# A change to a kernel

A Trainium2 kernel in Tile. Each change is traced through the code before it is run; then its result is given, and at the end why.

## The inputs

From the reference program:

~~~python
kernel_name = 'mk_seq_preln_d1_jaxref_r8_92c32f'
~~~

The reference program's inputs, by name, type and shape:

~~~text
L0_attn_x: float32 [16, 256, 128]
L0_attn_norm_w: float32 [128]
L0_attn_op_w: float32 [128, 128]
L0_attn_op_b: float32 [128]
L0_attn_f_in_w: float32 [514, 64]
L0_attn_f_conv_w: float32 [384, 4]
L0_attn_f_conv_b: float32 [384]
L0_attn_f_dt_bias: float32 [2]
L0_attn_f_A_log: float32 [2]
L0_attn_f_D: float32 [2]
L0_attn_f_gnorm_w: float32 [128]
L0_attn_f_outp_w: float32 [64, 128]
L0_attn_b_in_w: float32 [514, 64]
L0_attn_b_conv_w: float32 [384, 4]
L0_attn_b_conv_b: float32 [384]
L0_attn_b_dt_bias: float32 [2]
L0_attn_b_A_log: float32 [2]
L0_attn_b_D: float32 [2]
L0_attn_b_gnorm_w: float32 [128]
L0_attn_b_outp_w: float32 [64, 128]
L0_ffn_gate_w: float32 [64, 128]
L0_ffn_gate_bias: float32 [64]
L0_ffn_Wg: float32 [64, 88, 128]
L0_ffn_Wu: float32 [64, 88, 128]
L0_ffn_Wd: float32 [64, 128, 88]
L0_ffn_Sg: float32 [176, 128]
L0_ffn_Su: float32 [176, 128]
L0_ffn_Sd: float32 [128, 176]
~~~

## The kernel

This version passes the check below. Parts that the changes do not touch are left out, as marked.

~~~python
from contextlib import ExitStack
import concourse.bass as bass
import concourse.tile as tile
from concourse import mybir
from concourse.masks import make_identity
from concourse._compat import with_exitstack
F32 = mybir.dt.float32
F32R = mybir.dt.float32r
I32 = mybir.dt.int32
AF = mybir.ActivationFunctionType
ALU = mybir.AluOpType
AX = mybir.AxisListType
PE = mybir.EngineType.PE
SP = mybir.EngineType.SP
ACT = mybir.EngineType.Activation
P = 128
NB = 16
L = 256
H = 128
E = 64
IH = 88
HW = H + E
RW = HW + 1
EPS = 1e-5
SENT = -3.0e38
BIG = 524288.0
NTK = NB * L // 128
TPE = NTK + 1
NT = (8 * NTK + E - 1 + 3) // 4 * 4
NACC = 3
XZ = 2
NTS = 292
GROUPS = (2, 2, 2, 2, 2, 2, 2, 2)
SO = (0, 3, 6)
YO = (0, 3, 6)
OO = (0, 5, 10)
BO = (0, 1, 3)
DO = (0, 0, 0)
LO = (0, 0, 1)
LBB = 3
FS = 6
LLB = 2
NS = 3
PRE = 4
XZB = 8
BCB = 3
XQB = 6
@with_exitstack
def block_kernel(ctx: ExitStack, tc: tile.TileContext, a: dict, out: bass.AP):
    nc = tc.nc
    vec, act, pe, pool, sp = nc.vector, nc.scalar, nc.tensor, nc.gpsimd, nc.sync
    cst = ctx.enter_context(tc.tile_pool(name="cst", bufs=1))
    dr = ctx.enter_context(tc.tile_pool(name="dr", bufs=1, space=bass.MemoryType.DRAM))
    attn = ctx.enter_context(ExitStack())
    pa = attn.enter_context(tc.tile_pool(name="pa", bufs=1, space=bass.MemoryType.PSUM))
    def psa(name):
        k = {"psu": "u", "pst": "u", "psp": "p", "psb": "b", "pss": "s", "psy": "y",
             "pso": "g", "psg": "g", "psw": "s"}[name[:3]]
        return pa.tile([P, 512], F32, tag="ps" + k, name=name, bufs=2 if k == "p" else 1)
    def psm(name):
        return pa.tile([P, 512], F32, tag="psr", name=name)
    def sm(hp, shape, dt, tag, n, name, **kw):
        w = 1
        for x in shape[1:]:
            w *= x
        t = hp.tile([shape[0], w * 2 // n], dt, tag=tag, name=name, **kw)[:, 0:w]
        return t if len(shape) == 2 else t.rearrange("p (a b) -> p a b", b=shape[2])
# ... lines 68 to 86 left out
        act.activation(q, g, AF.Silu, scale=-1.0)
# ... lines 88 to 96 left out
    xp = ctx.enter_context(tc.tile_pool(name="xp", bufs=1))
    xt = {}
    def load_x(b):
        t = xp.tile([P, 2, H], F32, name=f"xt{b}")
        sp.dma_start(t, a["x"][b * L:(b + 1) * L, :].rearrange("(i p) c -> p i c", p=P))
        xt[b] = t
    for b in range(PRE):
        load_x(b)
    def norm1(p2, b0, n):
        nt = 2 * n
        mv = sm(p2, [P, nt, 2], F32, "mv", n, f"mv{b0}")
        for g in range(n):
            for i in range(2):
                st = p2.tile([P, 6], F32, tag="st", name="st", bufs=3)
                vec.bn_stats(st, xt[b0 + g][:, i, :])
                vec.bn_aggr(mv[:, g * 2 + i, :], st)
        ve = sm(p2, [P, 2, nt], F32, "ve", n, "ve")
        vec.tensor_scalar(ve[:, 0, :], mv[:, :, 1], EPS, None, ALU.add)
        vec.tensor_scalar(ve[:, 1, :], mv[:, :, 1], 1.0 + EPS, EPS * EPS, ALU.mult, ALU.add)
        sc = sm(p2, [P, 2, nt], F32, "s12", n, "s12")
        small_rsqrt(p2, sc, ve, [P, 2, nt], "ra", n)
        ms = sm(p2, [P, 2, nt], F32, "ms12", n, "ms12")
        vec.scalar_tensor_tensor(ms, sc, -1.0, mv[:, :, 0].unsqueeze(1).to_broadcast([P, 2, nt]), ALU.mult, ALU.mult)
        vec.tensor_scalar(sc[:, 0, :], sc[:, 0, :], 1.0, None, ALU.add)
        return sc[:, 0, :], sc[:, 1, :], ms[:, 0, :], ms[:, 1, :]
    p0 = ctx.enter_context(tc.tile_pool(name="p0", bufs=2))
    early = norm1(p0, 0, GROUPS[0])
    wgu = cst.tile([P, E, 176], F32, name="wgu")
    used = [0]
    def tmp(rows, *shape):
        n = 1
        for v in shape:
            n *= v
        t = wgu.rearrange("p e i -> p (e i)")[0:rows, used[0]:used[0] + n]
        used[0] += n
        if len(shape) == 1:
            return t
        ax = " ".join("abc"[:len(shape)])
        return t.rearrange(f"p ({ax}) -> p {ax}", **dict(zip("abc", shape)))
    ident = cst.tile([P, P], F32, name="ident")
    make_identity(nc, ident)
    id2 = cst.tile([P, 4, P], F32, name="id2")
# ... lines 139 to 141 left out
    WB, WA, WC = [], [], []
    prm = cst.tile([P, 16], F32, name="prm")
    act.dma_start(prm, a["prm"])
    nw, gn, da_, dd_ = prm[:, 0:2], prm[:, 2:4], prm[:, 8:12], prm[:, 12:16]
    CB = [prm[:, 4 + 2 * d:6 + 2 * d] for d in range(2)]
# ... lines 147 to 160 left out
    onesf = cst.tile([P, P], F32, name="onesf")
    pool.memset(onesf, 1.0)
    onesr = cst.tile([P, P], F32R, name="onesr")
    vec.tensor_copy(onesr, onesf)
    trin = cst.tile([P, P], F32R, name="trin")
# ... lines 166 to 170 left out
    negr = cst.tile([P, P], F32R, name="negr")
    vec.tensor_scalar(negr, onesf, -1.0, None, ALU.mult)
    uinc = cst.tile([E, E], F32, name="uinc")
# ... lines 174 to 176 left out
    iot = cst.tile([E, NT], F32, name="iot")
    pool.iota(iot, pattern=[[1, NT]], base=0, channel_multiplier=0,
              allow_small_or_imprecise_dtypes=True)
    ecol = cst.tile([E, 1], F32, name="ecol")
    pool.iota(ecol, pattern=[[0, 1]], base=0, channel_multiplier=1, allow_small_or_imprecise_dtypes=True)
    e63 = cst.tile([E, 1], F32, name="e63")
    vec.tensor_scalar(e63, ecol, float(E - 1), None, ALU.is_equal)
    erow = cst.tile([1, E], F32, name="erow")
    pool.iota(erow, pattern=[[1, E]], base=0, channel_multiplier=0, allow_small_or_imprecise_dtypes=True)
    crow = cst.tile([1, E], F32R, name="crow")
    vec.tensor_scalar(crow, erow, float(TPE * P), float(P), ALU.mult, ALU.add)
    zero = cst.tile([P, RW], F32, name="zero")
    pool.memset(zero, 0.0)
    pool.iota(zero[:, HW:RW].bitcast(I32), pattern=[[0, 1]], base=0, channel_multiplier=1)
    trow = cst.tile([P, NTK], I32, name="trow")
    pool.iota(trow, pattern=[[P, NTK]], base=P, channel_multiplier=1)
    hr = cst.tile([E, 388], F32R, name="hr")
    vec.tensor_copy(hr, hf)
    vec.tensor_tensor(hr[32:64, :], hf[32:64, :], hr[32:64, :].bitcast(F32), ALU.subtract)
    BR = [hr[:, 0:130], hr[:, 130:260]]
    OB = hr[:, 260:388]
    for d in range(2):
        wi, cw = wi2[:, d, :], cw2[:, d]
        wb = cst.tile([P, 514], F32, name=f"wb{d}")
        wa = cst.tile([P, 384], F32, name=f"wa{d}")
# ... lines 202 to 211 left out
        ps = psa(f"pswc{d}")
        pe.matmul(ps[:, 0:P], ow2[:, d, :], op2[:, d, :], start=True, stop=True)
        wc = cst.tile([P, P], F32, name=f"wc{d}")
        vec.tensor_scalar(wc, ps[:, 0:P], gn[:, d:d + 1], None, ALU.mult)
        WC.append(wc)
    nA = cst.tile([P, 4], F32, name="nA")
# ... lines 218 to 228 left out
    p1 = attn.enter_context(tc.tile_pool(name="p1", bufs=1))
    p2 = attn.enter_context(tc.tile_pool(name="p2", bufs=2))
    SB = [[cst.tile([P, 260], F32, name=f"sb{d}_{k}") for k in range(NS)] for d in range(2)]
# ... lines 232 to 234 left out
    wgate = cst.tile([P, E], F32, name="wgate")
    gbias = cst.tile([P, E], F32, name="gbias")
    wsh = cst.tile([P, 352], F32, name="wsh")
    hT = cst.tile([P, NTK, P], F32, name="hT")
    zac = cst.tile([P, H], F32, name="zac")
    wsd = cst.tile([IH, 2, H], F32, name="wsd")
    wd = cst.tile([IH, E, H], F32, name="wd")
    DA = dr.tile([8 * NB, P], F32, name="da")
    XD = dr.tile([E * TPE + 1, P, RW], F32, name="xd")
    AC = [dr.tile([(NTK + 1) * P, H], F32, name=f"ac{i}") for i in range(NACC)]
    def load_ffn(i, after):
        def hold(t):
            vec.tensor_copy(t, after[0:t.shape[0], :])
        if i == 0:
            sp.dma_start(wgate, a["gatew"])
            sp.dma_start(gbias, a["gateb"].partition_broadcast(P))
        elif i == -1:
            sp.dma_start(XD[E * TPE], zero)
            for q in range(4):
                sp.dma_start(XD[0:E * TPE].rearrange("(e t) p h -> t p e h", t=TPE)[0, :, q * 16:(q + 1) * 16],
                             zero.unsqueeze(1).to_broadcast([P, 16, RW]))
        elif i < 9:
            q = i - 1
            hold(wgu[:, q * 8, 0:1])
            sp.dma_start(wgu[:, q * 8:(q + 1) * 8, :], a["wgu"][:, q * 8:(q + 1) * 8, :])
        elif i < 13:
            q = i - 9
            hold(wd[:, q * 16, 0:1])
            sp.dma_start(wd[:, q * 16:(q + 1) * 16, :], a["wd"][:, q * 16:(q + 1) * 16, :])
        elif i < 13 + NACC:
            q = i - 13
            if q == 0:
                hold(wsh[:, 0:1])
                sp.dma_start(wsh, a["wsh"])
                sp.dma_start(wsd, a["wsd"])
                hold(zac[:, 0:1])
                vec.memset(zac, 0.0)
            sp.dma_start(AC[q][0:P, :], zac)
            for n0 in (0, NTK // 2):
                n1 = n0 + NTK // 2
                sp.dma_start(AC[q][P * (n0 + 1):P * (n1 + 1), :].rearrange("(n p) h -> p n h", p=P),
                             zac.unsqueeze(1).to_broadcast([P, NTK // 2, H]))
    U, T = {}, {}
    def st_norm(b, g, stats):
        s1, s2, ms1, ms2 = stats
        xn = p2.tile([P, 2, 2, 2, 64], F32, tag="xn", name=f"xn{b}", bufs=1)
        for i in range(2):
            c = g * 2 + i
            xi = xt[b][:, i, :].rearrange("p (d c) -> p d c", d=2)
            act.activation(xn[:, i], xi.unsqueeze(2).to_broadcast([P, 2, 2, 64]), AF.Identity,
                           scale=s2[:, c:c + 1], bias=ms2[:, c:c + 1])
            act.activation(xt[b][:, i, :], xt[b][:, i, :], AF.Identity, scale=s1[:, c:c + 1], bias=ms1[:, c:c + 1])
        T[b] = {"xn": xn}
    def st_u(b, d):
        xn = T[b]["xn"]
        S = SB[d][b % NS]
        psu = psa(f"psu{b}{d}")
        for i in range(2):
            pe.transpose(psu[:, i * P:(i + 1) * P], xn[:, i, d].rearrange("p k c -> p (k c)"), ident)
        for k in range(2):
            h0 = 64 * k
            sh = 4 - k
            dst = S[h0:h0 + 64, sh:sh + L]
            s_ = psu[h0:h0 + 64, 0:L]
            if d == 1:
                s_ = s_[:, ::-1]
            act.copy(dst, s_)
        U[b, d] = {"S": S}
    def st_p(b, d, dtr):
        u = U[b, d]
        S = u["S"]
        xz = p2.tile([P, 2, 256], F32, tag="xz", name=f"xz{b}{d}", bufs=XZB)
        for i in range(2):
            psp = psa(f"psp{b}{d}{i}")
            t0 = 3 + i * P
            pe.matmul(psp[:, 0:258], S[:, t0:t0 + P], WB[d][:, 0:258], start=True, stop=False)
            pe.matmul(psp[:, 0:130], onesr[0:64, :], BR[d], start=False, stop=False)
            pe.matmul(psp[:, 2:130], S[:, t0 - 2:t0 - 2 + P], WA[d][:, 0:128], start=False, stop=True)
            act.copy(dtr.rearrange("p (b d h i) -> p b d h i", i=2, d=2, h=2)[:, pos[b], d, :, i], psp[:, 0:2])
            act.activation(xz[:, i, :], psp[:, 2:258], AF.Silu)
        u["xz"] = xz
    def st_bc(b, d):
        u = U[b, d]
        S = u["S"]
        psb = psa(f"psb{b}{d}")
        for k, t in ((0, "bt"), (1, "ct")):
            o = p2.tile([P, L], F32, tag=t, name=f"{t}{b}{d}", bufs=BCB)
            pe.matmul(psb[:, k * L:(k + 1) * L], WB[d][:, 258 + k * 128:386 + k * 128], S[:, 3:3 + L],
                      start=True, stop=False)
            pe.matmul(psb[:, k * L:(k + 1) * L], WA[d][:, 128 + k * 128:256 + k * 128], S[:, 1:1 + L],
                      start=False, stop=True)
            u[t] = o
        for k, t in ((0, "bt"), (1, "ct")):
            act.activation(u[t], psb[:, k * L:(k + 1) * L], AF.Silu, bias=CB[d][:, k:k + 1])
    def st_dt(dtr, n):
        c = 8 * n
        shp = [P, c]
        av = sm(p2, shp, F32, "av", n, "av")
        vec.scalar_tensor_tensor(av, dtr, -1.0, dtr, ALU.mult, ALU.max)
        s = exp_neg(p2, None, av, shp, "ea", n)
        zz = sm(p2, shp, F32, "zz", n, "zz")
        vec.tensor_scalar(zz, s, -1.0, 2.0, ALU.mult, ALU.add)
        vec.reciprocal(zz, zz)
        vec.tensor_tensor(zz, zz, s, ALU.mult)
        ww = sm(p2, shp, F32, "ww", n, "ww")
        vec.tensor_tensor(ww, zz, zz, ALU.mult)
        po = sm(p2, shp, F32, "po", n, "po")
        vec.tensor_scalar(po, ww, 1.0 / 15, None, ALU.mult)
        for o in (13, 11, 9, 7, 5, 3):
            vec.scalar_tensor_tensor(po, po, 1.0 / o, ww, ALU.add, ALU.mult)
        vec.scalar_tensor_tensor(po, po, 1.0, zz, ALU.add, ALU.mult)
        dt = sm(p2, shp, F32, "dt", n, "dt", bufs=3)
        vec.tensor_scalar(dt, dtr, 0.0, None, ALU.max)
        vec.scalar_tensor_tensor(dt, po, 2.0, dt, ALU.mult, ALU.add)
        a2 = sm(p2, shp, F32, "a2", n, "a2")
        vec.tensor_tensor(a2.rearrange("p (b k i) -> p b k i", k=4, i=2), dt.rearrange("p (b k i) -> p b k i", k=4, i=2),
                          nA.unsqueeze(1).unsqueeze(3).to_broadcast([P, n, 4, 2]), ALU.mult)
        dA = sm(p2, shp, F32, "dA", n, "dA")
        exp_neg(p2, dA, a2, shp, "eb", n)
        vec.memset(dA[0:1, :].rearrange("p (m i) -> p m i", i=2)[:, :, 0], 0.0)
        return dA, dt
    def st_dat(b0, n, dA, dt):
        c = 8 * n
        pst = psa(f"pst{b0}")
        pe.transpose(pst[0:c, 0:P], dA, ident)
        dAT = p2.tile([16, P], F32, tag="dAT", name="dAT")[0:c, :]
        act.copy(dAT, pst[0:c, 0:P])
        sp.dma_start(DA[8 * b0:8 * b0 + c, :], dAT)
        ssq = sm(p2, [P, 4 * n], F32, "ssq", n, "ssq", bufs=3)
        for b in range(b0, b0 + n):
            T[b]["dt"] = dt
            T[b]["ssq"] = ssq[:, (b - b0) * 4:(b - b0) * 4 + 4]
        T[b0]["ssqg"] = ssq
    def st_lb(b, d):
        t = p2.tile([P, 512], F32, tag="lb", name=f"lb{b}{d}", bufs=LBB)
        r0 = 8 * b + 4 * d
        sp.dma_start(t, DA[r0:r0 + 4, :].rearrange("m t -> (m t)").partition_broadcast(P))
        U[b, d]["lb"] = t
    def st_scan(b, d):
        lb = U[b, d]["lb"]
        LL = p2.tile([P, 768], F32, tag="LL", name=f"LL{b}{d}", bufs=LLB)
        vec.tensor_tensor_scan(LL[:, 0:512], lb, id2.rearrange("p a b -> p (a b)"), 0.0, ALU.mult, ALU.add)
        for h in range(2):
            vec.tensor_tensor_scan(LL[:, 512 + h * P:512 + h * P + P], lb[:, h * 256 + P:h * 256 + 256], ident, 0.0,
                                   ALU.mult, ALU.add)
        U[b, d]["L"] = LL
    def st_m(b, d):
        u = U[b, d]
        bt, ct, LL, dt, xz = u["bt"], u["ct"], u["L"], T[b]["dt"], u["xz"]
        pss = psa(f"pss{b}{d}")
        pe.matmul(pss[:, 0:256], bt[:, 0:P], ct, start=True, stop=True)
        pe.matmul(pss[:, 256:384], bt[:, P:2 * P], ct[:, P:2 * P], start=True, stop=True)
        xd = p2.tile([P, 2, P], F32, tag="xdt", name=f"xd{b}{d}")
        for h in range(2):
            for i in range(2):
                c = pos[b] * 8 + d * 4 + h * 2 + i
                act.activation(xd[:, i, h * 64:(h + 1) * 64], xz[:, i, h * 64:(h + 1) * 64], AF.Copy, scale=dt[:, c:c + 1])
        u["xd"] = xd
        for o, w, q in ((0, 256, 0), (512, 128, 256)):
            L = LL[:, o:o + 2 * w].rearrange("p (h t) -> p h t", h=2)
            vec.tensor_tensor(L, pss[:, q:q + w].unsqueeze(1).to_broadcast([P, 2, w]), L, ALU.mult)
    def st_y(b, d):
        u = U[b, d]
        xz, xd, M, ssq = u["xz"], u["xd"], u["L"], T[b]["ssq"]
        psy = psa(f"psy{b}{d}")
        for h in range(2):
            hs = slice(h * 64, (h + 1) * 64)
            y0 = psy[:, h * 64:h * 64 + 64]
            y1 = psy[:, 128 + h * 64:128 + h * 64 + 64]
            pe.matmul(y0, M[:, h * 256:h * 256 + P], xd[:, 0, hs], start=True, stop=True)
            pe.matmul(y1, M[:, h * 256 + P:h * 256 + 256], xd[:, 0, hs], start=True, stop=False)
            pe.matmul(y1, M[:, 512 + h * P:512 + h * P + P], xd[:, 1, hs], start=False, stop=True)
        yi = psy[:, 0:256].rearrange("p (i c) -> p i c", i=2)
        for h in range(2):
            hs = slice(h * 64, (h + 1) * 64)
            vec.scalar_tensor_tensor(xz[:, :, hs], xz[:, :, hs], dd_[:, 2 * d + h:2 * d + h + 1], yi[:, :, hs],
                                     ALU.mult, ALU.add)
        gt = xz[:, :, 128:256]
        vec.tensor_tensor(gt, xz[:, :, 0:128], gt, ALU.mult)
        for i in range(2):
            c = d * 2 + i
            act.activation(xz[:, i, 0:128], gt[:, i, :], AF.Square, accum_out=ssq[:, c:c + 1])
    def st_rg(b0, n):
        vr = sm(p2, [P, 4 * n], F32, "vr", n, "vr")
        vec.tensor_scalar(vr, T[b0]["ssqg"], 1.0 / 128, EPS, ALU.mult, ALU.add)
        rg = sm(p2, [P, 4 * n], F32, "rg", n, "rg")
        small_rsqrt(p2, rg, vr, [P, 4 * n], "rg", n)
        for g in range(n):
            for d in range(2):
                gt = U[b0 + g, d]["xz"][:, :, 128:256]
                for i in range(2):
                    c = g * 4 + d * 2 + i
                    act.activation(gt[:, i, :], gt[:, i, :], AF.Copy, scale=rg[:, c:c + 1])
    def st_gt(b):
        T[b]["gT"] = []
        for d in range(2):
            gt = U[b, d]["xz"][:, :, 128:256]
            psg = psa(f"psg{b}{d}")
            for i in range(2):
                pe.transpose(psg[:, i * P:(i + 1) * P], gt[:, i, :], ident)
            gT = p2.tile([P, L], F32, tag=f"gT{d}", name=f"gT{b}{d}")
            s_ = psg[:, 0:L]
            if d == 1:
                s_ = s_[:, ::-1]
            act.copy(gT, s_)
            T[b]["gT"].append(gT)
    def st_o(b, g, mv2):
        gTs = T[b]["gT"]
        pso = psa(f"pso{b}")
        for i in range(2):
            o = pso[:, i * P:(i + 1) * P]
            pe.matmul(o, onesr[0:64, :], OB, start=True, stop=False)
            pe.matmul(o, gTs[0][:, i * P:(i + 1) * P], WC[0], start=False, stop=False)
            pe.matmul(o, gTs[1][:, i * P:(i + 1) * P], WC[1], start=False, stop=True)
        vec.tensor_tensor(xt[b], pso[:, 0:256].rearrange("p (i c) -> p i c", i=2), xt[b], ALU.add)
        for i in range(2):
            st = p2.tile([P, 6], F32, tag="st2", name="st2")
            vec.bn_stats(st, xt[b][:, i, :])
            vec.bn_aggr(mv2[:, g * 2 + i, :], st)
    def route(b0, n, state, mv2):
        nt, k0 = 2 * n, 2 * b0
        ve2 = sm(p2, [P, nt], F32, "ve2", n, "ve2")
        vec.tensor_scalar(ve2, mv2[:, :, 1], EPS, None, ALU.add)
        s3 = sm(p2, [P, nt], F32, "s3", n, "s3")
        small_rsqrt(p2, s3, ve2, [P, nt], "rc", n)
        ms3 = sm(p2, [P, nt], F32, "ms3", n, "ms3")
        vec.scalar_tensor_tensor(ms3, mv2[:, :, 0], -1.0, s3, ALU.mult, ALU.mult)
        hn = p2.tile([P, 4, RW], F32, tag="hn", name=f"hn{b0}", bufs=3)[:, 0:nt, :]
        vec.tensor_copy(hn[:, :, HW].bitcast(I32), trow[:, k0:k0 + nt])
        msk = p2.tile([P, 4, E], F32R, tag="msk", name=f"msk{b0}")[:, 0:nt, :]
        sc = p2.tile([P, 4, E], F32, tag="sc", name="sc", bufs=1)[:, 0:nt, :]
        psh = psm(f"psh{b0}")
        for g in range(n):
            for i in range(2):
                q = g * 2 + i
                act.activation(hn[:, q, 0:H], xt[b0 + g][:, i, :], AF.Identity, scale=s3[:, q:q + 1],
                               bias=ms3[:, q:q + 1])
                pe.transpose(psh[:, q * P:(q + 1) * P], hn[:, q, 0:H], ident)
        act.copy(hT[:, k0:k0 + nt, :], psh[:, 0:nt * P].rearrange("p (q s) -> p q s", q=nt))
        yield
        psl = psm(f"psl{b0}")
        for q in range(nt):
            pe.matmul(psl[:, q * E:(q + 1) * E], hT[:, k0 + q, :], wgate, start=True, stop=True)
        n8 = nt * 8
        act.activation(sc, psl[:, 0:nt * E].rearrange("p (q e) -> p q e", q=nt), AF.Sigmoid)
        ch = p2.tile([P, 4, E], F32, tag="ch", name="ch", bufs=1)[:, 0:nt, :]
        vec.tensor_tensor(ch, sc, gbias.unsqueeze(1).to_broadcast([P, nt, E]), ALU.add)
        c8 = ch.rearrange("p n (g e) -> p (n g) e", e=8)
        hi4 = sm(p1, [P, n8, 4], F32, "hi4", n, "hi4")
        lo4 = sm(p1, [P, n8, 4], F32, "lo4", n, "lo4")
        vec.tensor_tensor(hi4, c8[:, :, 0:4], c8[:, :, 4:8], ALU.max)
        vec.tensor_tensor(lo4, c8[:, :, 0:4], c8[:, :, 4:8], ALU.min)
        w = 4
        while w > 1:
            w //= 2
            h_ = sm(p1, [P, n8, w], F32, f"h_{w}", n, "h_")
            m_ = sm(p1, [P, n8, w], F32, f"m_{w}", n, "m_")
            l_ = sm(p1, [P, n8, w], F32, f"l_{w}", n, "l_")
            vec.tensor_tensor(h_, hi4[:, :, 0:w], hi4[:, :, w:2 * w], ALU.max)
            vec.tensor_tensor(m_, hi4[:, :, 0:w], hi4[:, :, w:2 * w], ALU.min)
            vec.tensor_tensor(l_, lo4[:, :, 0:w], lo4[:, :, w:2 * w], ALU.max)
            vec.tensor_tensor(l_, l_, m_, ALU.max)
            hi4, lo4 = h_, l_
        gsx = sm(p2, [P, nt, 12], F32, "gsx", n, "gsx")
# ... lines 499 to 501 left out
        yield
        m8 = sm(p2, [P, nt, 8], F32, "m8", n, "m8")
        for q in range(nt):
            vec.max(m8[:, q, :], gsx[:, q, 0:8])
        vec.memset(m8[:, :, 4:8], -SENT)
        gr = sm(p2, [P, nt, 12], F32, "gr", n, "gr")
# ... lines 508 to 515 left out
        rp = p2.tile([P, 4, E], F32, tag="rp", name="rp", bufs=1)[:, 0:nt, :]
        for q in range(nt):
            vec.max(t8[:, q, :], mk[:, q, :])
            vec.match_replace(rp[:, q, :], t8[:, q, :], mk[:, q, :], SENT)
        vec.tensor_scalar(msk, rp, -1.0e38, None, ALU.is_lt)
# ... lines 521 to 523 left out
        vec.tensor_scalar(smv, smv, 1e-20, None, ALU.add)
        vec.reciprocal(smv, smv)
        vec.scalar_tensor_tensor(hn[:, :, H:HW], sc, 2.5, smv.unsqueeze(2).to_broadcast([P, nt, E]),
                                 ALU.mult, ALU.mult)
        yield
        psk = psm(f"psk{b0}")
        for q in range(nt):
            o = psk[:, q * E:(q + 1) * E]
            pe.matmul(o, negr[0:1, :], crow, start=True, stop=False)
            pe.matmul(o, trin, msk[:, q, :], start=False, stop=(k0 + q == 0))
            cur = p2.tile([P, E], F32R, tag="cum", name=f"cum{k0 + q}", bufs=4)
            if k0 + q == 0:
                vec.tensor_copy(cur, msk[:, q, :].bitcast(F32))
            else:
                pe.matmul(o, negr, state[-1], start=False, stop=True)
                vec.tensor_tensor(cur, state[-1].bitcast(F32), msk[:, q, :].bitcast(F32), ALU.add)
            state.append(cur)
        key = p2.tile([P, 4, E], F32, tag="key", name=f"key{k0}")[:, 0:nt, :]
        vec.scalar_tensor_tensor(key, psk[:, 0:nt * E].rearrange("p (n e) -> p n e", e=E), BIG,
                                 msk.bitcast(F32), ALU.add, ALU.mult)
        k8 = sm(p2, [P, nt, 8], F32, "k8", n, "k8")
        for q in range(nt):
            vec.max(k8[:, q, :], key[:, q, :])
        idx = sm(p2, [P, nt, 8], I32, "idx", n, "idx")
        vec.tensor_scalar(idx, k8, -1.0, BIG, ALU.mult, ALU.add)
        xrows = XD.rearrange("t p h -> (t p) h")
        for q in range(nt):
            for j in range(8):
                ins = pool.indirect_dma_start(
                    out=xrows, out_offset=bass.IndirectOffsetOnAxis(ap=idx[:, q, j:j + 1], axis=0),
                    in_=hn[:, q, :], in_offset=None)
                ins = getattr(ins, "ins", ins)
                tc.declare_no_dep(ins, group="x", reason="slots of distinct (token, expert) pairs differ")
                tc.add_to_no_dep_group("x", ins)
        yield
    def tables(cum):
        pst = psm("psc")
        pe.matmul(pst[0:E, 0:2], cum, onesr[:, 0:2], start=True, stop=True)
        cnt = p1.tile([E, 1], F32, tag="cnt", name="cnt")
        vec.tensor_copy(cnt, pst[0:E, 0:1])
        ti = p1.tile([E, 1], I32, tag="ti", name="ti")
        vec.tensor_scalar(ti, cnt, 127.0, None, ALU.add)
        vec.tensor_scalar(ti, ti, 7, None, ALU.arith_shift_right)
        tf = p1.tile([E, 1], F32, tag="tf", name="tf")
        vec.tensor_copy(tf, ti)
        pse = psm("psf")
        pe.matmul(pse[0:E, 0:1], uinc, tf, start=True, stop=True)
        en = p1.tile([E, 1], F32, tag="en", name="en")
        vec.tensor_copy(en, pse[0:E, 0:1])
        st_ = p1.tile([E, 1], F32, tag="st_", name="st_")
        vec.tensor_tensor(st_, en, tf, ALU.subtract)
        cf = p1.tile([E, 2], F32, tag="cf", name="cf")
        vec.scalar_tensor_tensor(cf[:, 0:1], ecol, float(TPE * P), cnt, ALU.mult, ALU.add)
        vec.scalar_tensor_tensor(cf[:, 0:1], en, -float(P), cf[:, 0:1], ALU.mult, ALU.add)
        vec.tensor_scalar(cf[:, 0:1], cf[:, 0:1], float(P), None, ALU.add)
        vec.scalar_tensor_tensor(cf[:, 1:2], e63, float(E * TPE * P), cf[:, 0:1], ALU.mult, ALU.subtract)
        ge0 = p2.tile([P, 512], F32, tag="lb", name="ge0", bufs=LBB)[0:E, 0:NT]
        vec.tensor_scalar(ge0, iot, st_, None, ALU.is_ge)
        ge1 = p2.tile([P, 512], F32, tag="lb", name="ge1", bufs=LBB)[0:E, 0:NT]
        vec.tensor_scalar(ge1, iot, en, None, ALU.is_ge)
        psx = psm("psx0")
        pe.matmul(psx[0:1, 0:NT], onesf[0:E, 0:1], ge1, start=True, stop=True)
        eid = cst.tile([1, NT], I32, name="eid")
        vec.tensor_scalar(eid, psx[0:1, 0:NT], float(E - 1), None, ALU.min)
        psx = psm("psx1")
        pe.matmul(psx[0:1, 0:NT], cf[:, 0:1], ge0, start=True, stop=False)
        pe.matmul(psx[0:1, 0:NT], cf[:, 1:2], ge1, start=False, stop=True)
        rf = p2.tile([P, 768], F32, tag="LL", name="rf", bufs=LLB)[0:1, 0:NT]
        vec.scalar_tensor_tensor(rf, iot[0:1, :], float(P), psx[0:1, 0:NT], ALU.mult, ALU.add)
        rx = cst.tile([1, NT], I32, name="rx")
        vec.tensor_scalar(rx, rf, float(E * TPE * P), None, ALU.min)
        return eid, rx
    def regs(ap, eng, hi):
        _, v = nc.values_load_multi_w_load_instructions(
            ap, engines=[eng], min_val=0, max_val=hi,
            skip_runtime_bounds_check_because="counts and clamps keep it inside")
        return v
    def experts(eid, rx):
        xrows = XD.rearrange("t p h -> (t p) h")
        S = {}
        def load(j):
            if (j - S["j0"]) % 8 == 0:
                S["x"] = regs(rx[0:1, j:min(j + 8, S["j1"])], SP, E * TPE * P)
            xq = p3.tile([P, 4, RW], F32, tag="xq", name=f"xq{j}", bufs=XQB)
            for q in range(4):
                sp.dma_start(xq[:, q, :], xrows[bass.ds(S["x"][(j - S["j0"]) % 8 + q], P), :])
            S["xq", j] = xq
        def tx(j):
            xq = S["xq", j]
            psx = pb.tile([P, 512], F32, tag="px", name=f"px{j}")
            for q in range(4):
                pe.transpose(psx[:, q * P:(q + 1) * P], xq[:, q, 0:H], ident)
            xT = p3.tile([P, 4, P], F32, tag="xT", name=f"xT{j}")
            act.copy(xT, psx.rearrange("p (q s) -> p q s", q=4))
            S["xT", j] = xT
        def gu(j, h):
# ... lines 620 to 623 left out
            psg = pb.tile([P, 512], F32, tag="pg", name=f"pg{j}_{h}")
# ... lines 625 to 628 left out
            hh = p3.tile([P, 2, IH], F32, tag="hh", name=f"hh{j}_{h}", bufs=4)
# ... lines 630 to 632 left out
        def th(j):
            pst = pb.tile([P, 512], F32, tag="pt", name=f"pt{j}")
            for h in range(2):
                for q in range(2):
                    pe.transpose(pst[0:IH, (2 * h + q) * P:(2 * h + q + 1) * P], S["hh", j, h][:, q, :], ident)
            hT = p3.tile([IH, 4, P], F32, tag="hTe", name=f"hTe{j}")
            vec.tensor_copy(hT, pst[0:IH, :].rearrange("p (q s) -> p q s", q=4))
            S["hT", j] = hT
        def down(j):
# ... lines 642 to 644 left out
            psy = pb.tile([P, 512], F32, tag="py", name=f"py{j}")
# ... lines 646 to 648 left out
            yq = p3.tile([P, 4, H], F32, tag="yq", name=f"yq{j}", bufs=3)
# ... lines 650 to 657 left out
        def shared(b, step):
            if step == 0:
                S["sT"] = p3.tile([IH, 4, P], F32, tag="sT", name=f"sT{b}")
            if step < 2:
                i = step
                psg = pb.tile([P, 512], F32, tag="pg", name=f"psg{b}{i}")
                pe.matmul(psg[:, 0:352], hT[:, 2 * b + i, :], wsh, start=True, stop=True)
                sg = p3.tile([P, 176], F32, tag="sg", name=f"sg{b}{i}")
# ... lines 666 to 668 left out
            elif step == 2:
                pst = pb.tile([P, 512], F32, tag="pt", name=f"pst{b}")
# ... lines 671 to 675 left out
            else:
                psy = pb.tile([P, 512], F32, tag="py", name=f"psy{b}")
# ... lines 678 to 704 left out
        _, more = nc.values_load_multi_w_load_instructions(
            rx[0:1, NTS:NTS + 1], min_val=0, max_val=E * TPE * P,
            skip_runtime_bounds_check_because="counts and clamps keep it inside")
        with tc.If(more[0] < E * TPE * P):
            tiles(NTS, NT)
    def total():
        for n0 in range(0, NTK, 4):
            ts = []
            for i in range(NACC):
                t = p3.tile([P, 4, H], F32, tag=f"fs{i}", name=f"fs{i}_{n0}", bufs=3)
                (sp, act)[i % 2].dma_start(
                    t, AC[i][P * (n0 + 1):P * (n0 + 5), :].rearrange("(n p) h -> p n h", p=P))
                ts.append(t)
            for i in range(1, NACC):
                vec.tensor_tensor(ts[0], ts[0], ts[i], ALU.add)
            for g in range(2):
                vec.tensor_tensor(ts[0][:, 2 * g:2 * g + 2, :], ts[0][:, 2 * g:2 * g + 2, :], xt[n0 // 2 + g], ALU.add)
            sp.dma_start(out[P * n0:P * (n0 + 4), :].rearrange("(n p) h -> p n h", p=P), ts[0])
    cums = []
    pend = []
    def run(queue, n):
        for _ in range(n):
            while queue:
                try:
                    next(queue[0])
                    break
                except StopIteration:
                    queue.pop(0)
    def side():
        run(pend, 1)
    first, pos, gn, gix = [], {}, {}, {}
    for i, n in enumerate(GROUPS):
        first.append(sum(GROUPS[:i]))
        for b in range(first[i], first[i] + n):
            pos[b], gn[b], gix[b] = b - first[i], n, i
    at = {}
    def plan(name, item, step):
        step = max(step, at.get((name, "last"), 0))
        at[name, "last"] = step
        at.setdefault((name, step), []).append(item)
    for i, n in enumerate(GROUPS):
        u0, u1 = 2 * first[i], 2 * (first[i] + n)
        for u in range(u0, u1):
            bd = (u // 2, u % 2)
            plan("p", bd, u)
            plan("bc", bd, u + BO[n])
            plan("scan", bd, max(u + SO[n], at.get(("scan", "last"), -1) + 1))
            plan("y", bd, max(u + YO[n], at.get(("y", "last"), -1) + 1))
        plan("norm", i, u0 - 2)
        plan("dt", i, u1 - 1)
        plan("dat", i, u1 - 1 + DO[n])
        y1 = at["y", "last"]
        plan("rg", i, y1)
        for b in range(first[i], first[i] + n):
            for d in range(2):
                plan("lb", (b, d), u1 - 1 + DO[n] + LO[n] + (2 * pos[b] + d) * (n > 1))
        for b in range(first[i], first[i] + n):
            plan("gt", b, max(u0 + OO[n], y1 + 1) + pos[b])
            plan("o", b, max(u0 + OO[n], y1 + 1) + pos[b] + (n > 1))
    end = max(t for _, t in at if t != "last")
    stats, mvs, dtrs, dts = {}, {}, {}, {}
    loaded = PRE
    units = []
    for k in range(-2, end + 1):
        def todo(name):
            return at.get((name, k), [])
        for i in todo("norm"):
            while loaded < min(first[i] + GROUPS[i] + PRE, NB):
                load_x(loaded)
                loaded += 1
            stats[i] = norm1(p2, first[i], GROUPS[i]) if i else early
            n = GROUPS[i]
            mvs[i] = p2.tile([P, 4, 2], F32, tag="mv2", name=f"mv2{i}", bufs=6)[:, 0:2 * n, :]
            dtrs[i] = p2.tile([P, 16], F32, tag="dtr", name=f"dtr{i}", bufs=3)[:, 0:8 * n]
        if k == 0:
            load_ffn(0, None)
        elif k == XZ:
            load_ffn(-1, None)
        elif k >= FS:
            load_ffn(k - FS + 1, U[units[-1]]["xz"][:, 0, 0:1])
        for b in todo("gt"):
            st_gt(b)
        side()
        for b, d in todo("scan"):
            st_scan(b, d)
            st_m(b, d)
        side()
        for b in todo("o"):
            st_o(b, pos[b], mvs[gix[b]])
            if pos[b] == gn[b] - 1:
                pend.append(route(first[gix[b]], gn[b], cums, mvs[gix[b]]))
        side()
        for b, d in todo("p"):
            if d == 0:
                st_norm(b, pos[b], stats[gix[b]])
            st_u(b, d)
            st_p(b, d, dtrs[gix[b]])
            units.append((b, d))
        side()
        for b, d in todo("y"):
            st_y(b, d)
        for i in todo("rg"):
            st_rg(first[i], GROUPS[i])
        side()
        for b, d in todo("bc"):
            st_bc(b, d)
        for i in todo("dt"):
            dts[i] = st_dt(dtrs[i], GROUPS[i])
        for i in todo("dat"):
            st_dat(first[i], GROUPS[i], *dts[i])
        for b, d in todo("lb"):
            st_lb(b, d)
        side()
    while pend:
        run(pend, 1)
    tabs = tables(cums[-1])
    attn.close()
    pb = ctx.enter_context(tc.tile_pool(name="pb", bufs=2, space=bass.MemoryType.PSUM))
    p3 = ctx.enter_context(tc.tile_pool(name="p3", bufs=2))
    experts(*tabs)
    total()
def _layout(inp):
    import numpy as np
    def g(n):
        return np.asarray(inp[n])
    A = "L0_attn_"
    F = "L0_ffn_"
    r = {"x": g(A + "x").reshape(NB * L, H)}
    nw = g(A + "norm_w")
    prm = [np.concatenate([nw[d * 64:(d + 1) * 64]] * 2)[:, None] for d in range(2)]
# ... lines 835 to 848 left out
    rows = []
# ... lines 850 to 861 left out
def kernel(**inputs):
# ... lines 863 to 867 left out
    arrays, aps = {}, {}
    for name, v in _layout(inputs).items():
        arrays[f"in_{name}_dram"] = v
        aps[name] = nc.dram_tensor(f"in_{name}_dram", v.shape, _mybir.dt.from_np(v.dtype), kind="ExternalInput").ap()
    out = nc.dram_tensor("out_0_dram", (NB * L, H), F32, kind="ExternalOutput").ap()
# ... lines 873 to 877 left out
~~~

## The check

Each version is built for the chip and then run in the instruction-level simulator with its race detector on. The run must end, and the outputs must be finite and agree with the reference within bounds. A version can fail by a data race, a semaphore race, a deadlock, NaN or inf, wrong values, a read of memory that it has not written, or a refusal by the build. The simulator fills memory that was never written with NaN and refuses most reads of bytes that still belong to an earlier tile. Tile gives a tile its slot at its first write; tiles of one tag take their slots in the order in which the code first writes them, while other ready work may be reordered; a deadlock over slots is found when the kernel is built.

## Change 1, to the kernel above

~~~diff
--- before.py
+++ after.py
@@ -1,4 +1,5 @@
 from contextlib import ExitStack
+from functools import partial
 import concourse.bass as bass
 import concourse.tile as tile
 from concourse import mybir
@@ -13,6 +14,7 @@
 PE = mybir.EngineType.PE
 SP = mybir.EngineType.SP
 ACT = mybir.EngineType.Activation
+DVE = mybir.EngineType.DVE
 P = 128
 NB = 16
 L = 256
@@ -28,7 +30,8 @@
 TPE = NTK + 1
 NT = (8 * NTK + E - 1 + 3) // 4 * 4
 NACC = 3
-XZ = 2
+XZ = 0
+MS = {PE, ACT, DVE}
 NTS = 292
 GROUPS = (2, 2, 2, 2, 2, 2, 2, 2)
 SO = (0, 3, 6)
@@ -38,17 +41,223 @@
 DO = (0, 0, 0)
 LO = (0, 0, 1)
 LBB = 3
-FS = 6
+FS = 1
 LLB = 2
 NS = 3
 PRE = 4
 XZB = 8
 BCB = 3
 XQB = 6
+class Order:
+    LAT = {("PE", "PE"): 0.0, ("DVE", "DVE"): 0.13, ("Activation", "Activation"): 0.14,
+           ("DVE", "Activation"): 0.13, ("Activation", "DVE"): 0.14,
+           ("PE", "DVE"): 0.2, ("PE", "Activation"): 0.2}
+    def __init__(self, nc):
+        self.ops, self.on = [], True
+        self.acc, self.tags, self.inst = {}, {}, {}
+        self.banks, self.uses, self.wait = {}, {}, {}
+        self.prio = 0
+    def engine(self, name, real):
+        return _Engine(self, name, real)
+    @staticmethod
+    def region(ap):
+        lo = hi = 0
+        dims = [list(x) for x in ap.ap]
+        off = ap.offset
+        if str(ap.space).endswith(bass.MemoryType.DRAM):
+            for st, n in dims:
+                lo, hi = lo + min(0, st * (n - 1)), hi + max(0, st * (n - 1))
+            return 0, 1, off + lo, off + hi + 1
+        if str(ap.space).endswith(bass.MemoryType.PSUM):
+            return 0, 1, 0, 1
+        ps = 1
+        for x in ap.tensor.shape[1:]:
+            ps *= x
+        for st, n in dims[1:]:
+            lo, hi = lo + min(0, st * (n - 1)), hi + max(0, st * (n - 1))
+        p0, f0 = off // ps, off % ps
+        return p0, p0 + dims[0][1], f0 + lo, f0 + hi + 1
+    def add(self, eng, fn, writes, reads, cost, tail=0.0, skip=()):
+        i = len(self.ops)
+        deps = {}
+        for aps, w in ((reads, False), (writes, True)):
+            for ap in aps:
+                t = ap.tensor
+                if t.name in skip:
+                    continue
+                r = self.region(ap)
+                log = self.acc.get(t.name)
+                if log is None:
+                    log = self.acc[t.name] = []
+                    self.open_tile(t)
+                for j in self.wait.get(t.name, ()):
+                    deps[j] = 1
+                keep = []
+                for j, q, wj in log:
+                    hit = q[0] < r[1] and r[0] < q[1] and q[2] < r[3] and r[2] < q[3]
+                    if hit and (w or wj) and j != i:
+                        deps[j] = max(deps.get(j, 0), int(w))
+                    if not (w and hit and r[0] <= q[0] and q[1] <= r[1] and r[2] <= q[2] and q[3] <= r[3]):
+                        keep.append((j, q, wj))
+                keep.append((i, r, w))
+                self.acc[t.name] = keep
+                u = self.uses.setdefault(t.name, [])
+                if not u or u[-1] != i:
+                    u.append(i)
+        self.ops.append([eng, fn, deps, cost, tail, self.prio, (writes or reads)[0].tensor.name])
+    def open_tile(self, t):
+        tag = getattr(t, "tag", None)
+        if tag is None:
+            return
+        bufs = t.bufs or t.tag_meta.bufs
+        seq = self.tags.setdefault(tag, [])
+        if str(getattr(t, "_space", "")).endswith(bass.MemoryType.PSUM):
+            self.banks[t.name] = (tag, bufs)
+        elif len(seq) >= bufs:
+            self.wait[t.name] = self.uses[seq[-bufs]]
+        seq.append(t.name)
+    def schedule(self):
+        import heapq
+        ops = self.ops
+        n = len(ops)
+        before = {}
+        for name in self.banks:
+            us = self.uses[name]
+            pes = [i for i in us if ops[i][0] == "PE"]
+            need = {j for i in us for j, w in ops[i][2].items() if (w or i in pes) and j < us[0]}
+            kind = name[:3]
+            if kind in before:
+                need.add(before[kind])
+            before[kind] = us[0]
+            for i in pes:
+                for j in need:
+                    ops[i][2].setdefault(j, 0)
+        succ = [[] for _ in range(n)]
+        left = [0] * n
+        for i, o in enumerate(ops):
+            for j in o[2]:
+                succ[j].append(i)
+            left[i] = len(o[2])
+        last = {name: set(self.uses[name]) for name in self.banks}
+        held, free = {}, dict(self.banks.values())
+        for name, us in last.items():
+            for u in us:
+                held.setdefault(u, []).append(name)
+        taken = set()
+        ready = [0.0] * n
+        avail, future, clock, parked = {}, {}, {}, {}
+        for i in range(n):
+            e = ops[i][0]
+            for m in (avail, future):
+                m.setdefault(e, [])
+            clock.setdefault(e, 0.0)
+            if not left[i]:
+                heapq.heappush(future[e], (0.0, i))
+        start = [None] * n
+        releases = []
+        for _ in range(n):
+            while True:
+                best = None
+                for e in clock:
+                    if avail[e]:
+                        t = clock[e]
+                    elif future[e]:
+                        t = max(clock[e], future[e][0][0])
+                    else:
+                        continue
+                    if best is None or t < best[0]:
+                        best = (t, e)
+                if releases and (best is None or releases[0][0] <= best[0]):
+                    t, tag = heapq.heappop(releases)
+                    free[tag] += 1
+                    for i in parked.pop(tag, []):
+                        heapq.heappush(future[ops[i][0]], (max(t, ready[i]), i))
+                    continue
+                t, e = best
+                while future[e] and future[e][0][0] <= t:
+                    i = heapq.heappop(future[e])[1]
+                    heapq.heappush(avail[e], (ops[i][5], i))
+                i = heapq.heappop(avail[e])[1]
+                need = [self.banks[x][0] for x in held.get(i, ()) if x not in taken]
+                full = [tag for tag in need if not free[tag]]
+                if not full:
+                    break
+                parked.setdefault(full[0], []).append(i)
+            for tag in need:
+                free[tag] -= 1
+            taken.update(held.get(i, ()))
+            start[i] = t
+            clock[e] = t + ops[i][3]
+            done = clock[e] + ops[i][4]
+            for name in held.get(i, ()):
+                last[name].discard(i)
+                if not last[name]:
+                    heapq.heappush(releases, (done + 0.15, self.banks[name][0]))
+            for j in succ[i]:
+                left[j] -= 1
+                ready[j] = max(ready[j], done + self.LAT.get((e, ops[j][0]), 0.2))
+                if not left[j]:
+                    heapq.heappush(future[ops[j][0]], (ready[j], j))
+        return start
+    def issue(self):
+        start = self.schedule()
+        self.on = False
+        self.start = start
+        for i in sorted(range(len(start)), key=lambda i: (start[i], i)):
+            self.ops[i][1]()
+class _Engine:
+    def __init__(self, order, name, real):
+        self._o, self._n, self._r = order, name, real
+    def __getattr__(self, m):
+        f = getattr(self._r, m)
+        o, eng = self._o, self._n
+        def call(*args, **kw):
+            if not o.on:
+                return f(*args, **kw)
+            aps = [x for x in list(args) + list(kw.values()) if hasattr(x, "ap") and hasattr(x, "tensor")]
+            out = kw["out"] if "out" in kw else args[0]
+            writes = [out] + ([kw["accum_out"]] if "accum_out" in kw else [])
+            reads = [x for x in aps if not any(x is w for w in writes)]
+            n = 1
+            for v in out.shape[1:]:
+                n *= v
+            if eng == "DVE":
+                for x in aps:
+                    k = 1
+                    for v in x.shape[1:]:
+                        k *= v
+                    n = max(n, k)
+            tail = 0.0
+            if m == "dma_start":
+                c = 0.45 if eng == "SP" else 0.07
+                tail = 2.4 + n * out.shape[0] * 4 / 3.0e5
+            elif eng == "PE":
+                k = args[1]
+                w = k.shape[-1]
+                if m == "transpose":
+                    c = 0.107
+                elif k.dtype == F32R:
+                    c = max(n / 2400, 0.107)
+                else:
+                    c = 4 * max(n, w) / 2400
+            elif eng == "Activation":
+                c = 0.05 + n / 1200 + 0.115 * sum(hasattr(kw.get(x), "ap") for x in ("scale", "bias"))
+            elif m == "memset":
+                c = 0.02 + n / 1900
+            elif m == "reciprocal":
+                c = 0.07 + n / 160
+            elif m in ("tensor_copy", "tensor_scalar"):
+                c = 0.065 + n / 1920
+            else:
+                c = 0.065 + n / 960 + 0.06 * (m == "scalar_tensor_tensor" and hasattr(args[2], "ap"))
+            o.add(eng, lambda: f(*args, **kw), writes, reads, c, tail)
+        return call
 @with_exitstack
 def block_kernel(ctx: ExitStack, tc: tile.TileContext, a: dict, out: bass.AP):
     nc = tc.nc
-    vec, act, pe, pool, sp = nc.vector, nc.scalar, nc.tensor, nc.gpsimd, nc.sync
+    R = Order(nc)
+    vec, act, pe, pool, sp = (R.engine(n, e) for n, e in (
+        ("DVE", nc.vector), ("Activation", nc.scalar), ("PE", nc.tensor), ("Pool", nc.gpsimd), ("SP", nc.sync)))
     cst = ctx.enter_context(tc.tile_pool(name="cst", bufs=1))
     dr = ctx.enter_context(tc.tile_pool(name="dr", bufs=1, space=bass.MemoryType.DRAM))
     attn = ctx.enter_context(ExitStack())
@@ -451,6 +660,12 @@
             st = p2.tile([P, 6], F32, tag="st2", name="st2")
             vec.bn_stats(st, xt[b][:, i, :])
             vec.bn_aggr(mv2[:, g * 2 + i, :], st)
+    def scatter(rows, ix, src):
+        ins = nc.gpsimd.indirect_dma_start(out=rows, out_offset=bass.IndirectOffsetOnAxis(ap=ix, axis=0),
+                                           in_=src, in_offset=None)
+        ins = getattr(ins, "ins", ins)
+        tc.declare_no_dep(ins, group="x", reason="slots of distinct (token, expert) pairs differ")
+        tc.add_to_no_dep_group("x", ins)
     def route(b0, n, state, mv2):
         nt, k0 = 2 * n, 2 * b0
         ve2 = sm(p2, [P, nt], F32, "ve2", n, "ve2")
@@ -471,7 +686,6 @@
                                bias=ms3[:, q:q + 1])
                 pe.transpose(psh[:, q * P:(q + 1) * P], hn[:, q, 0:H], ident)
         act.copy(hT[:, k0:k0 + nt, :], psh[:, 0:nt * P].rearrange("p (q s) -> p q s", q=nt))
-        yield
         psl = psm(f"psl{b0}")
         for q in range(nt):
             pe.matmul(psl[:, q * E:(q + 1) * E], hT[:, k0 + q, :], wgate, start=True, stop=True)
@@ -499,7 +713,6 @@
         vec.memset(gsx[:, :, 8:12], -SENT)
         vec.tensor_tensor(gsx[:, :, 0:8], hi4.rearrange("p (n g) o -> p n (g o)", n=nt),
                           lo4.rearrange("p (n g) o -> p n (g o)", n=nt), ALU.add)
-        yield
         m8 = sm(p2, [P, nt, 8], F32, "m8", n, "m8")
         for q in range(nt):
             vec.max(m8[:, q, :], gsx[:, q, 0:8])
@@ -525,7 +738,6 @@
         vec.reciprocal(smv, smv)
         vec.scalar_tensor_tensor(hn[:, :, H:HW], sc, 2.5, smv.unsqueeze(2).to_broadcast([P, nt, E]),
                                  ALU.mult, ALU.mult)
-        yield
         psk = psm(f"psk{b0}")
         for q in range(nt):
             o = psk[:, q * E:(q + 1) * E]
@@ -549,13 +761,8 @@
         xrows = XD.rearrange("t p h -> (t p) h")
         for q in range(nt):
             for j in range(8):
-                ins = pool.indirect_dma_start(
-                    out=xrows, out_offset=bass.IndirectOffsetOnAxis(ap=idx[:, q, j:j + 1], axis=0),
-                    in_=hn[:, q, :], in_offset=None)
-                ins = getattr(ins, "ins", ins)
-                tc.declare_no_dep(ins, group="x", reason="slots of distinct (token, expert) pairs differ")
-                tc.add_to_no_dep_group("x", ins)
-        yield
+                R.add("Pool", partial(scatter, xrows, idx[:, q, j:j + 1], hn[:, q, :]), [],
+                      [idx[:, q, j:j + 1], hn[:, q, :]], 1.04, 2.0)
     def tables(cum):
         pst = psm("psc")
         pe.matmul(pst[0:E, 0:2], cum, onesr[:, 0:2], start=True, stop=True)
@@ -721,103 +928,50 @@
                 vec.tensor_tensor(ts[0][:, 2 * g:2 * g + 2, :], ts[0][:, 2 * g:2 * g + 2, :], xt[n0 // 2 + g], ALU.add)
             sp.dma_start(out[P * n0:P * (n0 + 4), :].rearrange("(n p) h -> p n h", p=P), ts[0])
     cums = []
-    pend = []
-    def run(queue, n):
-        for _ in range(n):
-            while queue:
-                try:
-                    next(queue[0])
-                    break
-                except StopIteration:
-                    queue.pop(0)
-    def side():
-        run(pend, 1)
-    first, pos, gn, gix = [], {}, {}, {}
-    for i, n in enumerate(GROUPS):
-        first.append(sum(GROUPS[:i]))
-        for b in range(first[i], first[i] + n):
-            pos[b], gn[b], gix[b] = b - first[i], n, i
-    at = {}
-    def plan(name, item, step):
-        step = max(step, at.get((name, "last"), 0))
-        at[name, "last"] = step
-        at.setdefault((name, step), []).append(item)
-    for i, n in enumerate(GROUPS):
-        u0, u1 = 2 * first[i], 2 * (first[i] + n)
-        for u in range(u0, u1):
-            bd = (u // 2, u % 2)
-            plan("p", bd, u)
-            plan("bc", bd, u + BO[n])
-            plan("scan", bd, max(u + SO[n], at.get(("scan", "last"), -1) + 1))
-            plan("y", bd, max(u + YO[n], at.get(("y", "last"), -1) + 1))
-        plan("norm", i, u0 - 2)
-        plan("dt", i, u1 - 1)
-        plan("dat", i, u1 - 1 + DO[n])
-        y1 = at["y", "last"]
-        plan("rg", i, y1)
-        for b in range(first[i], first[i] + n):
+    pos = {}
+    loaded = PRE
+    b0 = 0
+    load_ffn(0, None)
+    nf = 0
+    for gi, n in enumerate(GROUPS):
+        bs = range(b0, b0 + n)
+        while loaded < min(b0 + n + PRE, NB):
+            load_x(loaded)
+            loaded += 1
+        stats = norm1(p2, b0, n) if b0 else early
+        mv2 = p2.tile([P, 4, 2], F32, tag="mv2", name=f"mv2{b0}", bufs=3)[:, 0:2 * n, :]
+        dtr = p2.tile([P, 16], F32, tag="dtr", name=f"dtr{b0}", bufs=3)[:, 0:8 * n]
+        units = [(b, d) for b in bs for d in range(2)]
+        for b in bs:
+            pos[b] = b - b0
+            st_norm(b, b - b0, stats)
             for d in range(2):
-                plan("lb", (b, d), u1 - 1 + DO[n] + LO[n] + (2 * pos[b] + d) * (n > 1))
-        for b in range(first[i], first[i] + n):
-            plan("gt", b, max(u0 + OO[n], y1 + 1) + pos[b])
-            plan("o", b, max(u0 + OO[n], y1 + 1) + pos[b] + (n > 1))
-    end = max(t for _, t in at if t != "last")
-    stats, mvs, dtrs, dts = {}, {}, {}, {}
-    loaded = PRE
-    units = []
-    for k in range(-2, end + 1):
-        def todo(name):
-            return at.get((name, k), [])
-        for i in todo("norm"):
-            while loaded < min(first[i] + GROUPS[i] + PRE, NB):
-                load_x(loaded)
-                loaded += 1
-            stats[i] = norm1(p2, first[i], GROUPS[i]) if i else early
-            n = GROUPS[i]
-            mvs[i] = p2.tile([P, 4, 2], F32, tag="mv2", name=f"mv2{i}", bufs=6)[:, 0:2 * n, :]
-            dtrs[i] = p2.tile([P, 16], F32, tag="dtr", name=f"dtr{i}", bufs=3)[:, 0:8 * n]
-        if k == 0:
-            load_ffn(0, None)
-        elif k == XZ:
+                st_u(b, d)
+                st_p(b, d, dtr)
+        dts = st_dt(dtr, n)
+        st_dat(b0, n, *dts)
+        for u in units:
+            st_bc(*u)
+            st_lb(*u)
+            st_scan(*u)
+            st_m(*u)
+            st_y(*u)
+        st_rg(b0, n)
+        for b in bs:
+            st_gt(b)
+            st_o(b, b - b0, mv2)
+        route(b0, n, cums, mv2)
+        if gi == XZ:
             load_ffn(-1, None)
-        elif k >= FS:
-            load_ffn(k - FS + 1, U[units[-1]]["xz"][:, 0, 0:1])
-        for b in todo("gt"):
-            st_gt(b)
-        side()
-        for b, d in todo("scan"):
-            st_scan(b, d)
-            st_m(b, d)
-        side()
-        for b in todo("o"):
-            st_o(b, pos[b], mvs[gix[b]])
-            if pos[b] == gn[b] - 1:
-                pend.append(route(first[gix[b]], gn[b], cums, mvs[gix[b]]))
-        side()
-        for b, d in todo("p"):
-            if d == 0:
-                st_norm(b, pos[b], stats[gix[b]])
-            st_u(b, d)
-            st_p(b, d, dtrs[gix[b]])
-            units.append((b, d))
-        side()
-        for b, d in todo("y"):
-            st_y(b, d)
-        for i in todo("rg"):
-            st_rg(first[i], GROUPS[i])
-        side()
-        for b, d in todo("bc"):
-            st_bc(b, d)
-        for i in todo("dt"):
-            dts[i] = st_dt(dtrs[i], GROUPS[i])
-        for i in todo("dat"):
-            st_dat(first[i], GROUPS[i], *dts[i])
-        for b, d in todo("lb"):
-            st_lb(b, d)
-        side()
-    while pend:
-        run(pend, 1)
+        for u in units:
+            nf += 1
+            if gi >= FS:
+                load_ffn(nf - 2 * sum(GROUPS[:FS]), U[u]["xz"][:, 0, 0:1])
+        b0 += n
     tabs = tables(cums[-1])
+    with tc.manual_schedule(engines=MS):
+        R.issue()
+    globals()['ORD'] = [(R.start[i], o[0], o[3], o[6]) for i, o in enumerate(R.ops)]
     attn.close()
     pb = ctx.enter_context(tc.tile_pool(name="pb", bufs=2, space=bass.MemoryType.PSUM))
     p3 = ctx.enter_context(tc.tile_pool(name="p3", bufs=2))
~~~

### Trace

1. The hunks in order.
 - Imports add `partial`; new names `DVE` and `MS`; `XZ` goes 2 to 0, `FS` 6 to 1.
 - New `Order` and `_Engine` record every call on `vec, act, pe, pool, sp`, list-schedule them, and replay them at `R.issue()`.
 - `scatter` leaves `route`, which loses its four inner `yield`s and its last one. The scatters enter through `R.add("Pool", ...)` with no recorded write.
 - The step plan becomes a plain loop over groups. `mv2` goes from `bufs=6` to 3.
 - `tables` is recorded, then `tc.manual_schedule(engines=MS)` wraps `R.issue()`. `experts` and `total` run after it.

2. Is `route` still a generator? With all the yields removed, `route(b0, n, cums, mv2)` runs its body at the call. `state.append(cur)` fills `cums`, so `cums[-1]` in `tables` exists: 32 entries from 8 groups of 4.

3. Do closures replay the right operands? `call` makes a fresh scope for each invocation and `lambda: f(*args, **kw)` binds that scope. `partial(scatter, xrows, idx[:, q, j:j + 1], hn[:, q, :])` binds at once. Rebinding `ts`, `hi4` or `cur` later cannot alter either.

4. What runs outside the recorder? `make_identity(nc, ident)` emits at once, ahead of its recorded readers. After `self.on = False` the wrapper returns `f(*args, **kw)`, so the `experts` and `total` calls go straight through, after all recorded ones. Lines 139-141, 166-170 and 202-211 are not shown.

5. Are in-place operations ordered? For `vec.reciprocal(zz, zz)` both arguments are one object, so `reads` drops it. The write still meets earlier entries: `if hit and (w or wj) and j != i` holds for every overlapping entry when `w` is true. The producer is a dependency, and later readers depend on this write. `accum_out` is added to `writes`. An entry is deleted only when a write covers it wholly, and that write already depends on it.

6. Regions. For SBUF, `p0, f0 = off // ps, off % ps` with negative steps handled by `min(0, st * (n - 1))`; the reversed reads `s_[:, ::-1]` are on PSUM, where the whole tile is one region. For DRAM, `DA[r0:r0 + 4, :]` broadcast is dims [0,128],[1,512] at offset r0*128: it meets the `dAT` write of rows 8*b0 to 8*b0+15. The lb load therefore follows the store.

7. SBUF slots. A tile waits on `self.uses[seq[-bufs]]`, so tile k follows every use of tile k-bufs. At any point of the emission at most one tile per residue is live, hence at most `bufs`. This holds only if the older tile has no use recorded after the newer tile's first access.
 - xz: 4 per group, 8 slots. Group 0 fills 0-3, group 1 fills 4-7, group 2 starts at 8. The holds that read group 1's xz are recorded before group 2 begins.
 - bt/ct: three slots, each unit finishes in `st_m`.
 - LL: two slots, finished in `st_y`.
 - lb: three slots, used in `st_scan`; `ge0` and `ge1` come last.
 - xn: one slot, `st_u` for both d comes before the next `st_norm`.
 - mv2 with 3: last used at the start of its `route`.
 - cum with 4: `state[-1]` is one back; `cums[-1]` is last.
 - p0 and p2 share tag names such as "mv" with equal `bufs`; the mixing only adds a wait on an earlier p0 tile.

8. SB ring: `SB[d][b % NS]` with NS = 3 is untagged. Block 3 overwrites block 0's region, and `st_u` depends through the region log on the `st_p` and `st_bc` reads of block 0. All are recorded earlier.

9. PSUM banks. `free` starts with `bufs` per tag; the first use of a tile decrements it, and the release is pushed at `done + 0.15` of the last use. A successor's start is therefore later than every use of its predecessor, and the sort by start preserves that. Can a held bank wait on another tile that needs it? `need` moves slot waits and other earlier needs onto every PE operation of the tile. psl takes "psr" only once the previous `sc` is free, since `deps[j] = 1` counts as w. For psh, the q = 1 activation is recorded after the first transpose; it needs xt, s3, ms3 and hn's slot, which the q = 0 activation, read by the first transpose, needs already. For psk, `cur` needs msk, the cum before it and cum four back, whose readers are a matmul and a DVE add of an earlier psk or of this psk's own q = 0. pss requires the LL scan first, which requires lb, DA and pst on tag "psu"; a psu holding that tag already has its S region free. No cycle appears in the printed tiles.

10. Accumulation groups: every PSUM tile is region (0,1,0,1), so its matmuls replay in recorded order. In psb, k = 0 closes before k = 1's `start=True`; psk closes each q. The Trainium skill says a `first_mm` clears the written bits of the whole bank on its quadrants; no open group is interrupted, because other tiles live at the same time use other banks.

11. Scatter against the zero fill. `R.add("Pool", ..., [], [...])` hides XD, so a scatter may be emitted before or after `load_ffn(-1, None)`. Could the fill erase rows? The fill writes t = 0 of each expert and block E*TPE. `crow` is e*TPE*P + P, so scattered rows lie from the second block on. The two sets are disjoint in either emission order, and Tile still sees each access. hn and idx reads are recorded, so hn's slot reuse after three groups waits on the scatters.

12. FFN loads: `nf - 2 * sum(GROUPS[:FS])` gives 1 for the first unit of group 1, where nf is 5, and 28 for the last. Indices 1 to 15 cover wgu (8), wd (4) and AC (3); larger ones match no branch. Index 0 and -1 are called directly. wgu also holds the setup temporaries: the holds and DMAs overlap those regions, so the log orders them after the setup reads.

13. Fixed order against Tile's reordering: PE, ACT and DVE follow the replay, while SP and Pool may move. The replay is a linear order satisfying data and slot needs, so following it cannot make a cycle; lb first writes stay in emitted order. `attn.close()` follows the issue, so p2 and pa tiles are written before closing.

14. Builder surface: `tc.manual_schedule`, `t.tag_meta.bufs`, `ap.space` and the string test with `bass.MemoryType.DRAM` are unproved by printed lines; of the last three the Trainium skill does not say. No operand changes engine or memory, and pool space only shrinks.

15. Weighing: no printed line yields a lost dependency, surplus live tile or bank cycle. The riskiest new access is the scatter emitted without XD in the log; `crow`'s `float(P)` offset closes it. What remains is hidden helpers and the builder's handling of the replay. The forecast is a pass, with a build-time deadlock or refusal as the main alternatives.

Verdict before the run: it passes the check (chance of passing: 66 in 100).

### Result

The version passed the check.

## Why change 1 passed

A near version deadlocked:

~~~text
DeadlockException: Deadlock detected!
Tile psp101_164 (needed by I-1619, InstMatmult from kernel.py::242) is waiting for a slot of tag 'psp' of pool 'pa' (bufs=2); all of that tag's slots are held by psp011_159, psp100_163.
Tile mv6_586 (needed by I-1514, InstBNStatsAggregate from kernel.py::242) is waiting for a slot of tag 'mv' of pool 'p2' (bufs=2); all of that tag's slots are held by mv2_284, mv4_435.
If the tiles on a line above must be live at the same time, raise bufs= for their tag or give some of them another tag.
  line 1015, in kernel: with _tile.TileContext(nc, schedule_with_timeline_sim=True) as tc:
~~~

From that version to this one (the hunks that bear on the fault; 5 others are left out):

~~~diff
--- before.py
+++ after.py
@@ -50,9 +50,11 @@
 XQB = 6
 class Order:
-    LAT = {("PE", "PE"): 0.0, ("DVE", "DVE"): 0.13, ("Activation", "Activation"): 0.13}
+    LAT = {("PE", "PE"): 0.0, ("DVE", "DVE"): 0.13, ("Activation", "Activation"): 0.14,
+           ("DVE", "Activation"): 0.13, ("Activation", "DVE"): 0.14,
+           ("PE", "DVE"): 0.2, ("PE", "Activation"): 0.2}
     def __init__(self, nc):
         self.ops, self.on = [], True
         self.acc, self.tags, self.inst = {}, {}, {}
-        self.banks, self.uses = {}, {}
+        self.banks, self.uses, self.wait = {}, {}, {}
         self.prio = 0
     def engine(self, name, real):
@@ -86,5 +90,7 @@
                 if log is None:
                     log = self.acc[t.name] = []
-                    self.open_tile(t, i, deps)
+                    self.open_tile(t)
+                for j in self.wait.get(t.name, ()):
+                    deps[j] = 1
                 keep = []
                 for j, q, wj in log:
@@ -99,6 +105,6 @@
                 if not u or u[-1] != i:
                     u.append(i)
-        self.ops.append([eng, fn, deps, cost, tail, self.prio])
-    def open_tile(self, t, i, deps):
+        self.ops.append([eng, fn, deps, cost, tail, self.prio, (writes or reads)[0].tensor.name])
+    def open_tile(self, t):
         tag = getattr(t, "tag", None)
         if tag is None:
@@ -109,6 +115,5 @@
             self.banks[t.name] = (tag, bufs)
         elif len(seq) >= bufs:
-            for j in self.uses[seq[-bufs]]:
-                deps[j] = 1
+            self.wait[t.name] = self.uses[seq[-bufs]]
         seq.append(t.name)
     def schedule(self):
~~~

The easiest break is a rotating SBUF tile whose parts are written by independent operations. `norm1` writes one `mv` tile through four `vec.bn_aggr(mv[:, g * 2 + i, :], st)` calls on disjoint columns, so `region` orders none of them after another.

The near version gave the slot wait to one operation only: `open_tile(t, i, deps)` put the older tile's uses into the deps of the first recorded access. A later-recorded aggregate of the same tile carried no such wait, and the list scheduler could place it earlier.

The message fits: `mv6_586`, needed by an `InstBNStatsAggregate`, waits while `mv2_284` and `mv4_435` hold both slots. DVE order is fixed by `manual_schedule`, so remaining DVE reads of `mv2` likely stand behind I-1514. The `psp101` line is likely a consequence, PE waiting on ACT, which waits on DVE; the message does not name that link.

This version stores `self.wait[t.name] = self.uses[seq[-bufs]]` and runs `for j in self.wait.get(t.name, ()):` at every access. No operation on a new tile can then be replayed before the old tile's uses. The rule, slot at first write, comes from the check's text; the failure from the message. The build found the deadlock, so that version had no program to reach a chip.

The trace in hindsight. Step 7 decided it, with step 13: "a tile waits on `self.uses[seq[-bufs]]`" and a replay that satisfies slot needs. Step 7 never quoted the loop that applies the wait to every access, nor asked about a tile's second, independent write, which is where the near version broke; the reason is right but incomplete.

Step 1 is false: "loses its four inner `yield`s and its last one" makes five; the diff removes four in all, three inner and the last. Nothing rests on it.

Step 14's open names (`tc.manual_schedule`, `t.tag_meta.bufs`, the string test on `ap.space`) are settled as far as building and passing the check goes. Step 9 was limited to printed tiles; the pass shows that the replay built without a slot deadlock, left-out lines included.

To carry over. When a kernel replays recorded operations in its own fixed engine order, check that the slot wait of a rotating SBUF tile is attached to every access of the new tile, since disjoint writes of one SBUF tile have no order among themselves.
